# A change to a kernel

A Trainium2 kernel in Tile. Each change is traced through the code before it is run; then its result is given, and at the end why.

## The inputs

From the reference program:

~~~python
kernel_name = 'mk_decoder_preln_d1_seqx_r4_e81e9e'
~~~

The reference program's inputs, by name, type and shape:

~~~text
x: float32 [16, 256, 256]
ctx_1024: float32 [16, 256, 256]
L0_attn_W_qkv: float32 [16, 256, 48]
L0_attn_W_out: float32 [16, 16, 256]
L0_xattn_ifgate_w: float32 [16, 768]
L0_xattn_ifgate_b: float32 [16]
L0_xattn_outnorm_w: float32 [256]
L0_ffn_router_w: float32 [256, 8]
L0_ffn_router_b: float32 [8]
L0_ffn_expert_up: float32 [8, 1024, 256]
L0_ffn_expert_down: float32 [8, 256, 1024]
~~~

## The kernel

This version passes the check below. Parts that the changes do not touch are left out, as marked.

~~~python
import math
from contextlib import ExitStack
import numpy as np
import concourse.bass as bass
import concourse.tile as tile
from concourse import mybir
from concourse.bass_utils import run_bass_kernel_spmd
from concourse.masks import make_identity
from concourse._compat import with_exitstack
F32 = mybir.dt.float32
I32 = mybir.dt.int32
SP = mybir.EngineType.SP
AF = mybir.ActivationFunctionType
ALU = mybir.AluOpType
AX = mybir.AxisListType
PSUM = bass.MemoryType.PSUM
P = 128
B, S, D = 16, 256, 256
NA, HA = 16, 16
NQ = NA // 4
NX, HX = 8, 32
E, FF = 8, 1024
SC = S // P
DC = D // P
FC = FF // P
GB = 8
# ... lines 27 to 33 stand in the diff
BACKEND_EPS = 5e-5
@with_exitstack
def decoder_layer(
    ctx: ExitStack,
    tc: tile.TileContext,
    x: bass.AP,
    cx: bass.AP,
    wqkv: bass.AP,
    wout: bass.AP,
    wgate: bass.AP,
    bgate: bass.AP,
    onorm: bass.AP,
    wrout: bass.AP,
    brout: bass.AP,
    wup: bass.AP,
    wdown: bass.AP,
    out: bass.AP,
):
# ... lines 52 to 57 stand in the diff
        for b in range(GB):
            nc.sync.dma_start(out=xg[:, b], in_=x[g * GB + b].rearrange("(c p) d -> p c d", p=P))
        xs.append(xg)
    def xtile(b, c):
# ... lines 62 to 69 stand in the diff
    nc.gpsimd.affine_select(
        out=upto, in_=ones, compare_op=ALU.is_ge, fill=0.0, base=0, pattern=[[1, P]], channel_multiplier=-1
    )
    mask_a = const.tile([P, S], F32, name="mask_a")
    nc.gpsimd.memset(mask_a, 0.0)
    nc.gpsimd.affine_select(
# ... lines 76 to 87 stand in the diff
        out=before, in_=before, compare_op=ALU.is_ge, fill=0.0, base=-1,
        pattern=[[1, E], [-1, E]], channel_multiplier=0,
# ... lines 90 to 102 stand in the diff
    wrout_sb = const.tile([P, DC, E], F32, name="wrout_sb")
# ... lines 104 to 116 stand in the diff
        nc.gpsimd.iota(i, pattern=pattern, base=base, channel_multiplier=by_partition)
        f = const.tile(shape, F32, name=name)
        nc.gpsimd.tensor_copy(f, i)
        return f
    regions = counted([P, E], [[B * S, E]], 0, 0, "regions")
# ... lines 122 to 143 stand in the diff
        for dc in range(DC):
            for c in range(SC):
                nc.tensor.transpose(ps[:, dc, c * P : (c + 1) * P], src(c, dc), ident)
        return ps
    with ExitStack() as mixers:
        att = mixers.enter_context(tc.tile_pool(name="att", bufs=2))
        big = mixers.enter_context(tc.tile_pool(name="big", bufs=1))
        ps_t = mixers.enter_context(tc.tile_pool(name="ps_t", bufs=2, space=PSUM))
        ps_s = mixers.enter_context(tc.tile_pool(name="ps_s", bufs=6, space=PSUM))
        wv_sb = big.tile([P, DC, NA * HA], F32, tag="wv_sb", name="wv_sb")
# ... lines 154 to 165 stand in the diff
        own = const.tile([P, P // NA], F32, name="own")
        nc.vector.tensor_reduce(own, ident.rearrange("p (i l) -> p i l", l=NA), AX.X, ALU.add)
        wq = const.tile([P, SC, NA], F32, name="wq")
        for c in range(SC):
            wsel = big.tile([P, NA, P // NA], F32, tag="wsel", name="wsel")
            nc.vector.tensor_tensor(
                wsel, ps.rearrange("p (n c i) -> p c n i", n=NA, c=SC)[:, c],
                own[:, None, :].to_broadcast([P, NA, P // NA]), ALU.mult,
            )
            nc.vector.tensor_reduce(wq[:, c, :], wsel, AX.X, ALU.add)
        vs, mxs = [], []
        for i in range(2):
            v = big.tile([P, SC, NA, HP], F32, tag=f"v{i}", name=f"v{i}")
# ... lines 179 to 212 stand in the diff
            if half == 0:
                seq[b][name] = att.tile([P, NQ, S], F32, tag=name, name=name)
            ps = ps_t.tile([P, 2, S], F32, tag="t", name=f"ps_{name}")
            for i in range(2):
                n = (2 * half + i) * 4
                for dc in range(DC):
                    nc.tensor.matmul(
                        ps[:, i, :],
                        lhsT=wqk_sb[:, dc, j, n : n + 4, :].rearrange("p n h -> p (n h)"),
                        rhs=xnt[:, dc, :],
                        start=dc == 0,
                        stop=dc == DC - 1,
                    )
            dst = seq[b][name][:, 2 * half : 2 * half + 2, :]
            if j == 0:
                nc.scalar.copy(dst, ps)
            else:
                nc.scalar.activation(dst, ps, AF.Identity, bias=extra[:, 0:1])
        def project_v(b):
            xnt = seq[b]["xnt"]
            ps = ps_t.tile([P, SC, D], F32, tag="t", name="ps_v")
            for c in range(SC):
                for dc in range(DC):
                    nc.tensor.matmul(
                        ps[:, c, :], lhsT=xnt[:, dc, c * P : (c + 1) * P], rhs=wv_sb[:, dc, :],
                        start=dc == 0, stop=dc == DC - 1,
                    )
# ... lines 240 to 245 stand in the diff
            ps = [ps_s.tile([P, 3 * P], F32, tag="s", name="ps_s") for _ in range(4)]
            for h in range(4):
                nc.tensor.matmul(
                    ps[h][:, :S], lhsT=qt[rows(h), quad, P:], rhs=kt[rows(h), quad, :], start=True, stop=True
                )
            for h in range(4):
                nc.tensor.matmul(
                    ps[h][:, S:], lhsT=qt[rows(h), quad, :P], rhs=kt[rows(h), quad, :P], start=True, stop=True
                )
# ... lines 255 to 281 stand in the diff
                nc.tensor.matmul(
                    ps[h][:, :S], lhsT=kt[rows(h), quad, :P], rhs=qa[rows(h), :], start=True, stop=True
                )
            for h in range(4):
                nc.tensor.matmul(
# ... lines 287 to 303 stand in the diff
                    pa[rows(h), :], lhsT=v[:, 0, 4 * quad + h, :], rhs=p[:, h, :S], start=True, stop=False,
                    tile_position=(0, HP * h), skip_group_check=True,
# ... lines 306 to 312 stand in the diff
            del quads[k]
        def by_token(b):
            avt = seq[b]["avt"]
            for c in range(SC):
                ps = ps_t.tile([P, NA, HP], F32, tag="t", name="ps_o")
                for quad in range(NQ):
                    nc.tensor.transpose(
                        ps[:, 4 * quad : 4 * quad + 4, :].rearrange("p n h -> p (n h)"),
                        avt[:, quad, c * P : (c + 1) * P], ident,
                    )
                rs = att.tile([P, NA], F32, tag="rs", name="rs")
                nc.vector.reciprocal(rs, ps[:, :, HA])
                nc.vector.tensor_tensor(rs, rs, wq[:, c, :], ALU.mult)
                nc.vector.tensor_tensor(
                    avs[b // GB][:, c, :, b % GB, :].rearrange("p h n -> p n h"),
                    ps[:, :, :HA], rs[:, :, None].to_broadcast([P, NA, HA]), ALU.mult,
                )
            del seq[b]
# ... lines 331 to 337 stand in the diff
                        nc.tensor.transpose(
                            ps[:, h, :], av[:, c, h0 + h, :, :].rearrange("p b n -> p (b n)"), ident
                        )
                    nc.scalar.copy(
                        o[:, :, :, h0 : h0 + 4].rearrange("p i l h -> p h i l"),
                        ps.rearrange("p h (i l) -> p h i l", l=NA),
                    )
                for i0 in range(0, 8, 4):
                    for sc in range(SC):
                        ps = ps_t.tile([P, 4, GB, NA], F32, tag="t", name="ps_x")
                        for i in range(4):
                            nc.tensor.transpose(
                                ps[:, i].rearrange("p b n -> p (b n)"),
                                o[:, i0 + i, sc * 8 : sc * 8 + 8, :].rearrange("p l h -> p (l h)"),
                                ident,
                            )
# ... lines 354 to 531 stand in the diff
                if done % GB == 0 and part == 0:
                    avs[done // GB] = big.tile([P, SC, HA, GB, NA], F32, tag="av", name="av")
                values(k - 4)
                if part == NQ - 1:
                    by_token(done)
                    if done % GB == GB - 1:
# ... lines 538 to 587 stand in the diff
    NBLK = (2 * B * S + E * (TB - 1)) // TB
    ROW = D + E + 1
    tokens = B * S
# ... lines 591 to 597 stand in the diff
    table = dram.tile([E * REGION + TB, ROW], F32, tag="table", name="table")
    acc = dram.tile([tokens + TB, D], F32, tag="acc", name="acc")
    for b in range(B):
        nc.sync.dma_start(
            out=acc[b * S : (b + 1) * S].rearrange("(c p) d -> p c d", p=P), in_=xs[b // GB][:, b % GB]
        )
    pad = moe.tile([P, SUB, ROW], F32, tag="pad", name="pad")
    nc.gpsimd.memset(pad, 0.0)
    nc.gpsimd.iota(
        pad[:, :, D + E :].bitcast(I32), pattern=[[P, SUB], [0, 1]], base=tokens, channel_multiplier=1
    )
    nc.sync.dma_start(out=acc[tokens:].rearrange("(c p) d -> p c d", p=P), in_=pad[:, :, :D])
    nc.sync.dma_start(out=table[E * REGION :].rearrange("(c p) d -> p c d", p=P), in_=pad)
    rows = moe.tile([P, NT, ROW], F32, tag="rows", name="rows")
    nc.gpsimd.iota(
        rows[:, :, D + E :].bitcast(I32), pattern=[[P, NT], [0, 1]], base=0, channel_multiplier=1
    )
    logit = moe.tile([P, NT, E], F32, tag="logit", name="logit")
    for b in range(B):
# ... lines 617 to 623 stand in the diff
        nc.scalar.copy(xt, ps)
        pe = ps_u.tile([E, S], F32, tag="u", name="ps_e")
        for dc in range(DC):
            nc.tensor.matmul(pe, lhsT=wrout_sb[:, dc, :], rhs=xt[:, dc, :], start=dc == 0, stop=dc == DC - 1)
        le = hpool.tile([E, S], F32, tag="le", name="le")
        nc.vector.tensor_copy(le, pe)
        pl = ps_d.tile([P, SC, E], F32, tag="d", name="ps_l")
        for c in range(SC):
            nc.tensor.transpose(pl[:, c, :], le[:, c * P : (c + 1) * P], ident[:E, :E])
        nc.vector.tensor_tensor(
            logit[:, b * SC : (b + 1) * SC, :], pl, brout_sb[:, None, :].to_broadcast([P, SC, E]), ALU.add
        )
    red = moe.tile([P, NT], F32, tag="red", name="red")
    nc.vector.tensor_reduce(red, logit, AX.X, ALU.max)
    nc.vector.tensor_tensor(logit, logit, red[:, :, None].to_broadcast([P, NT, E]), ALU.subtract)
    nc.scalar.activation(logit, logit, AF.Exp)
    nc.vector.tensor_reduce(red, logit, AX.X, ALU.add)
    nc.vector.reciprocal(red, red)
    prob = moe.tile([P, NT, E], F32, tag="prob", name="prob")
    nc.vector.tensor_tensor(prob, logit, red[:, :, None].to_broadcast([P, NT, E]), ALU.mult)
    other = prob[:, :, None, :].to_broadcast([P, NT, E, E])
    self_ = prob[:, :, :, None].to_broadcast([P, NT, E, E])
# ... lines 646 to 650 left out
    nc.vector.tensor_tensor(
        eqf, eqf, before.rearrange("p e k -> p (e k)")[:, None, :].to_broadcast([P, NT, E * E]), ALU.mult
    )
    nc.vector.tensor_tensor(gt, gt, eq, ALU.add)
    rank = moe.tile([P, NT, E], F32, tag="rank", name="rank")
    nc.vector.tensor_reduce(rank, gt, AX.X, ALU.add)
    nc.vector.scalar_tensor_tensor(rows[:, :, D : D + E], rank, 2.0, prob, ALU.is_lt, ALU.mult)
# ... lines 658 to 661 left out
    nc.tensor.matmul(inner.rearrange("p t e -> p (t e)"), lhsT=upto, rhs=selv, start=True, stop=True)
    total = ps_u.tile([P, NT, E], F32, tag="u", name="ps_tot")
    nc.tensor.matmul(total.rearrange("p t e -> p (t e)"), lhsT=ones, rhs=selv, start=True, stop=True)
    sums = [moe.tile([P, NT, E], F32, tag=f"sums{i}", name=f"sums{i}") for i in range(2)]
    nc.vector.tensor_copy(sums[0], total)
    sh = 1
    while sh < NT:
        nc.vector.tensor_copy(sums[1][:, :sh], sums[0][:, :sh])
        nc.vector.tensor_add(sums[1][:, sh:], sums[0][:, sh:], sums[0][:, : NT - sh])
# ... lines 671 to 705 left out
    sh = 1
# ... lines 707 to 714 left out
    shape = [P, NBLK, E]
    one = moe.tile(shape, F32, tag="one", name="one")
    tmp = moe.tile(shape, F32, tag="tmp", name="tmp")
    at = blocks[:, :, None].to_broadcast(shape)
# ... lines 719 to 762 left out
        ps = transposed(ps_t, lambda c, dc: r[:, c, dc * P : (dc + 1) * P])
# ... lines 764 to 808 left out
):
    import concourse.bacc as bacc
    wqkv = np.asarray(L0_attn_W_qkv).reshape(NA, DC, P, 3, HA).transpose(2, 1, 3, 0, 4)
    wgate = np.asarray(L0_xattn_ifgate_w).reshape(2 * NX, 3 * DC, P).transpose(2, 1, 0)
# ... lines 813 to 829 left out
    args = [
        nc.dram_tensor(k, v.shape, mybir.dt.from_np(v.dtype), kind="ExternalInput").ap() for k, v in arrays.items()
    ]
    args.append(nc.dram_tensor("out_x", (B, S, D), F32, kind="ExternalOutput").ap())
# ... lines 834 to 837 left out
~~~

## The check

Each version is built for the chip and then run in the instruction-level simulator with its race detector on. The run must end, and the outputs must be finite and agree with the reference within bounds. A version can fail by a data race, a semaphore race, a deadlock, NaN or inf, wrong values, a read of memory that it has not written, or a refusal by the build. The simulator fills memory that was never written with NaN and refuses most reads of bytes that still belong to an earlier tile. Tile gives a tile its slot at its first write; tiles of one tag take their slots in the order in which the code first writes them, while other ready work may be reordered; a deadlock over slots is found when the kernel is built.

## Change 1, to the kernel above

~~~diff
--- before.py
+++ after.py
@@ -27,7 +27,7 @@
 UB = 4
 TB = 256
 HP = 32
-LAG = 2
+PB = 3
 CAP = 15.0
 LN_EPS = 1e-5
 NORM_EPS = 1e-6
@@ -52,6 +52,8 @@
     nc = tc.nc
     const = ctx.enter_context(tc.tile_pool(name="const", bufs=1))
     xpool = ctx.enter_context(tc.tile_pool(name="x", bufs=1))
+    dram = ctx.enter_context(tc.tile_pool(name="dram", bufs=1, space=bass.MemoryType.DRAM))
+    nc.scalar.preload_act_table_set("natural_log_exp_and_others")
     xs = []
     for g in range(B // GB):
         xg = xpool.tile([P, GB, SC, D], F32, tag=f"x{g}", name=f"x{g}")
@@ -62,8 +64,6 @@
         return xs[b // GB][:, b % GB, c, :]
     ident = const.tile([P, P], F32, name="ident")
     make_identity(nc, ident)
-    negid = const.tile([UB * NX, UB * NX], F32, name="negid")
-    nc.vector.tensor_scalar(negid, ident[: UB * NX, : UB * NX], -1.0, None, ALU.mult)
     ones = const.tile([P, P], F32, name="ones")
     nc.gpsimd.memset(ones, 1.0)
     upto = const.tile([P, P], F32, name="upto")
@@ -76,12 +76,6 @@
         out=mask_a[:, P:], in_=mask_a[:, P:], compare_op=ALU.is_ge, fill=-1e10, base=0,
         pattern=[[-1, P]], channel_multiplier=1,
     )
-    mask_x = const.tile([P, 2 * P], F32, name="mask_x")
-    nc.gpsimd.memset(mask_x, 0.0)
-    nc.gpsimd.affine_select(
-        out=mask_x[:, :P], in_=mask_x[:, :P], compare_op=ALU.is_ge, fill=-1e30, base=0,
-        pattern=[[1, P]], channel_multiplier=-1,
-    )
     before = const.tile([P, E, E], F32, name="before")
     nc.gpsimd.memset(before, 1.0)
     nc.gpsimd.affine_select(
@@ -90,13 +84,6 @@
     )
     extra = const.tile([P, 1], F32, name="extra")
     nc.vector.tensor_reduce(extra, ident.rearrange("p (g h) -> p g h", h=HP)[:, :, HA], AX.X, ALU.add)
-    wout_sb = const.tile([P, 2, D], F32, name="wout_sb")
-    nc.sync.dma_start(out=wout_sb, in_=wout.rearrange("n h d -> (n h) d").rearrange("(c p) d -> p c d", p=P))
-    wgate_sb = const.tile([P, 3 * DC, 2 * NX], F32, name="wgate_sb")
-    nc.sync.dma_start(out=wgate_sb, in_=wgate)
-    nc.vector.tensor_add(wgate_sb[:, DC : 2 * DC, :], wgate_sb[:, DC : 2 * DC, :], wgate_sb[:, 2 * DC :, :])
-    bgate_sb = const.tile([P, 2 * NX], F32, name="bgate_sb")
-    nc.sync.dma_start(out=bgate_sb, in_=bgate.partition_broadcast(P))
     gain = const.tile([P, D], F32, name="gain")
     nc.sync.dma_start(out=gain, in_=onorm.partition_broadcast(P))
     nc.vector.tensor_scalar(gain, gain, 1.0, None, ALU.add)
@@ -104,13 +91,7 @@
     nc.sync.dma_start(out=wrout_sb, in_=wrout.rearrange("(c p) e -> p c e", p=P))
     brout_sb = const.tile([P, E], F32, name="brout_sb")
     nc.sync.dma_start(out=brout_sb, in_=brout.partition_broadcast(P))
-    ROWS = UB * NX
-    cums = []
-    for i in range(2):
-        cm = const.tile([ROWS, P + S], F32, name=f"cum{i}")
-        nc.vector.memset(cm[:, :P], -3.0e38)
-        cums.append(cm)
-    mean3 = const.tile([P, B * SC], F32, name="mean3")
+    mv3 = const.tile([P, B * SC, 2], F32, name="mv3")
     rstd3 = const.tile([P, B * SC], F32, name="rstd3")
     def counted(shape, pattern, base, by_partition, name):
         i = const.tile(shape, I32, name=f"{name}_i")
@@ -122,22 +103,18 @@
     numbers = counted([P, TB // P, E], [[P, TB // P], [0, E]], 0, 1, "numbers")
     thresholds = counted([P, B * S // TB], [[TB, B * S // TB]], 0, 0, "thresholds")
     blocks = counted([P, (2 * B * S + E * (TB - 1)) // TB], [[1, (2 * B * S + E * (TB - 1)) // TB]], 0, 0, "blocks")
-    def layer_norm_stats(pool, tiles, mean, rstd, tag):
-        n = len(tiles)
-        mv = pool.tile([P, n, 2], F32, tag=f"mv_{tag}", name="mv")
-        for i, t in enumerate(tiles):
+    def statistics(pool, b, mv, rstd):
+        for c in range(SC):
             st = pool.tile([P, 6], F32, tag="st", name="st", bufs=4)
-            nc.vector.bn_stats(st, t)
-            nc.vector.bn_aggr(mv[:, i, :], st)
-        nc.vector.tensor_copy(mean, mv[:, :, 0])
+            nc.vector.bn_stats(st, xtile(b, c))
+            nc.vector.bn_aggr(mv[:, c, :], st)
         nc.vector.tensor_scalar(rstd, mv[:, :, 1], LN_EPS, None, ALU.add)
-        nc.vector.reciprocal(rstd, rstd)
-        nc.scalar.activation(rstd, rstd, AF.Sqrt)
-    def normalized(xn, b, mean, rstd, i0):
+        nc.scalar.activation(rstd, rstd, AF.Ln)
+        nc.scalar.activation(rstd, rstd, AF.Exp, scale=-0.5)
+    def normalized(xn, b, mv, rstd):
         for c in range(SC):
-            nc.vector.tensor_scalar(
-                xn[:, c, :], xtile(b, c), mean[:, i0 + c : i0 + c + 1], rstd[:, i0 + c : i0 + c + 1],
-                ALU.subtract, ALU.mult,
+            nc.gpsimd.tensor_scalar(
+                xn[:, c, :], xtile(b, c), mv[:, c, 0:1], rstd[:, c : c + 1], ALU.subtract, ALU.mult
             )
     def transposed(pool, src):
         ps = pool.tile([P, DC, S], F32, tag="t", name="ps_t")
@@ -154,12 +131,14 @@
         nc.sync.dma_start(out=wv_sb, in_=wqkv[:, :, 2 * D :])
         wqk_sb = big.tile([P, DC, 2, NA, HP], F32, tag="wqk_sb", name="wqk_sb")
         nc.gpsimd.memset(wqk_sb, 0.0)
-        wqk_in = big.tile([P, DC, 2 * NA * HA], F32, tag="o", name="wqk_in")
+        wqk_in = att.tile([P, DC, 2 * NA * HA], F32, tag="mb", name="wqk_in")
         nc.sync.dma_start(out=wqk_in, in_=wqkv[:, :, : 2 * D])
         for dc in range(DC):
             nc.gpsimd.tensor_copy(
                 wqk_sb[:, dc, :, :, :HA], wqk_in[:, dc].rearrange("p (j n h) -> p j n h", j=2, h=HA)
             )
+        wout_sb = att.tile([P, 2, D], F32, tag="xn", name="wout_sb", bufs=3)
+        nc.sync.dma_start(out=wout_sb, in_=wout.rearrange("n h d -> (n h) d").rearrange("(c p) d -> p c d", p=P))
         ps = ps_t.tile([P, D], F32, tag="t", name="ps_wsum")
         for c in range(2):
             nc.tensor.matmul(ps, lhsT=ones, rhs=wout_sb[:, c, :], start=c == 0, stop=c == 1)
@@ -179,34 +158,24 @@
             nc.gpsimd.memset(v, 0.0)
             nc.gpsimd.memset(v[:, :, :, HA : HA + 1], 1.0)
             vs.append(v)
-        for i in range(3):
+        for i in range(2):
             m = big.tile([P, SC, 4, HP], F32, tag=f"mxs{i}", name=f"mxs{i}")
             nc.gpsimd.memset(m, 0.0)
             mxs.append(m)
         seq, quads = {}, {}
-        mv1 = big.tile([P, B * SC, 2], F32, tag="mv1", name="mv1")
-        rstd1 = big.tile([P, B * SC], F32, tag="rstd1", name="rstd1")
-        def moments(b):
-            for c in range(SC):
-                st = att.tile([P, 6], F32, tag="st", name="st", bufs=4)
-                nc.vector.bn_stats(st, xtile(b, c))
-                nc.vector.bn_aggr(mv1[:, b * SC + c, :], st)
-        def deviations(b0, b1):
-            part = slice(b0 * SC, b1 * SC)
-            nc.vector.tensor_scalar(rstd1[:, part], mv1[:, part, 1], LN_EPS, None, ALU.add)
-            nc.vector.reciprocal(rstd1[:, part], rstd1[:, part])
-            nc.scalar.activation(rstd1[:, part], rstd1[:, part], AF.Sqrt)
         def start1(b):
-            xn = att.tile([P, SC, D], F32, tag="xn", name="xn")
-            for c in range(SC):
-                nc.gpsimd.tensor_scalar(
-                    xn[:, c, :], xtile(b, c), mv1[:, b * SC + c, 0:1], rstd1[:, b * SC + c : b * SC + c + 1],
-                    ALU.subtract, ALU.mult,
-                )
+            mv = att.tile([P, SC, 2], F32, tag="mv1", name="mv1")
+            rstd = att.tile([P, SC], F32, tag="rstd1", name="rstd1")
+            statistics(att, b, mv, rstd)
+            xn = att.tile([P, SC, D], F32, tag="xn", name="xn", bufs=3)
+            normalized(xn, b, mv, rstd)
+            seq[b] = {"xn": xn}
+        def turn1(b):
+            xn = seq[b]["xn"]
             ps = transposed(ps_t, lambda c, dc: xn[:, c, dc * P : (dc + 1) * P])
-            xnt = att.tile([P, DC, S], F32, tag="xnt", name="xnt")
+            xnt = att.tile([P, DC, S], F32, tag="xnt", name="xnt", bufs=1)
             nc.scalar.copy(xnt, ps)
-            seq[b] = {"xnt": xnt}
+            seq[b]["xnt"] = xnt
         def project(b, half, name):
             xnt = seq[b]["xnt"]
             j = ("qt", "kt").index(name)
@@ -240,6 +209,12 @@
             nc.scalar.copy(vs[b % 2][:, :, :, :HA], ps.rearrange("p c (n h) -> p c n h", n=NA))
         def rows(h):
             return slice(HP * h, HP * h + HP)
+        def diagonals(p):
+            for block in (p[:, :, :P], p[:, :, S:]):
+                nc.gpsimd.affine_select(
+                    out=block, in_=block, compare_op=ALU.is_ge, fill=0.0, base=0,
+                    pattern=[[0, 4], [1, P]], channel_multiplier=-1,
+                )
         def maxima(k):
             b, quad = divmod(k, NQ)
             qt, kt = seq[b]["qt"], seq[b]["kt"]
@@ -255,27 +230,27 @@
             for h in range(4):
                 for c, part in ((1, slice(0, S)), (0, slice(S, 3 * P))):
                     n = part.stop - part.start
-                    masked = att.tile([P, S], F32, tag="masked", name="masked")
+                    masked = att.tile([P, S], F32, tag="masked", name="masked", bufs=1)
                     nc.vector.tensor_tensor_reduce(
                         out=masked[:, :n], in0=ps[h][:, part], in1=mask_a[:, S - n :], scale=-1.0, scalar=3.0e38,
-                        op0=ALU.add, op1=ALU.min, accum_out=mxs[k % 3][:, c, h, HA : HA + 1],
+                        op0=ALU.add, op1=ALU.min, accum_out=mxs[k % 2][:, c, h, HA : HA + 1],
                     )
             quads[k] = {}
         def queries(k):
             b, quad = divmod(k, NQ)
-            mx = mxs[k % 3]
+            mx = mxs[k % 2]
             ps = ps_t.tile([P, S], F32, tag="t", name="ps_mx")
             for c in range(SC):
                 nc.tensor.transpose(
                     ps[:, c * P : (c + 1) * P], mx[:, c].rearrange("p n h -> p (n h)"), ident
                 )
-            qa = att.tile([P, S], F32, tag="qa", name="qa", bufs=3)
+            qa = att.tile([P, S], F32, tag="qa", name="qa", bufs=2)
             nc.vector.tensor_tensor(qa, ps, seq[b]["qt"][:, quad, :], ALU.add)
             quads[k]["qa"] = qa
         def weights(k):
             b, quad = divmod(k, NQ)
             kt, qa = seq[b]["kt"], quads[k]["qa"]
-            p = att.tile([P, 4, 4 * P], F32, tag="p", name="p", bufs=3)
+            p = att.tile([P, 4, 3 * P], F32, tag="p", name="p", bufs=PB)
             quads[k]["p"] = p
             ps = [ps_s.tile([P, 3 * P], F32, tag="s", name="ps_st") for _ in range(4)]
             for h in range(4):
@@ -287,17 +262,13 @@
                     ps[h][:, S:], lhsT=kt[rows(h), quad, P:], rhs=qa[rows(h), P:], start=True, stop=True
                 )
             for h in range(4):
-                nc.scalar.activation(p[:, h, : 3 * P], ps[h], AF.Exp, scale=1.0 / math.sqrt(HA))
-            diag = p.rearrange("p h (c q) -> p (h c) q", c=2)[:, :, :P]
-            nc.gpsimd.affine_select(
-                out=diag, in_=diag, compare_op=ALU.is_ge, fill=0.0, base=0,
-                pattern=[[0, 8], [1, P]], channel_multiplier=-1,
-            )
+                nc.scalar.activation(p[:, h, :], ps[h], AF.Exp, scale=1.0 / math.sqrt(HA))
+            diagonals(p)
         def values(k):
             b, quad = divmod(k, NQ)
             p, v = quads[k]["p"], vs[b % 2]
             if quad == 0:
-                seq[b]["avt"] = att.tile([P, NQ, S], F32, tag="avt", name="avt")
+                seq[b]["avt"] = att.tile([P, NQ, S], F32, tag="avt", name="avt", bufs=1)
             pa = ps_t.tile([P, S], F32, tag="t", name="ps_av")
             for h in range(4):
                 nc.tensor.matmul(
@@ -306,7 +277,7 @@
                 )
             for h in range(4):
                 nc.tensor.matmul(
-                    pa[rows(h), P:], lhsT=v[:, 1, 4 * quad + h, :], rhs=p[:, h, S : 3 * P], start=False, stop=True,
+                    pa[rows(h), P:], lhsT=v[:, 1, 4 * quad + h, :], rhs=p[:, h, S:], start=False, stop=True,
                     tile_position=(0, HP * h), skip_group_check=True,
                 )
             nc.scalar.copy(seq[b]["avt"][:, quad, :], pa)
@@ -331,7 +302,7 @@
         def reorder(g):
             av = avs[g]
             for c in range(SC):
-                o = big.tile([P, P // NA, NA, HA], F32, tag="o", name="o")
+                o = att.tile([P, P // NA, NA, HA], F32, tag="mb", name="o")
                 for h0 in range(0, HA, 4):
                     ps = ps_t.tile([P, 4, P], F32, tag="t", name="ps_o")
                     for h in range(4):
@@ -354,178 +325,219 @@
                         at = c * 8 + i0
                         dst = xs[g][:, :, sc, :].rearrange("p b (n i) -> p b n i", i=NA)[:, :, :, at : at + 4]
                         nc.vector.tensor_tensor(dst, ps.rearrange("p i b n -> p b n i"), dst, ALU.add)
-        J = SC * UB
-        N = J * NX
-        half = UB * NX
+        wg = big.tile([P, 2 * DC, 2, HP], F32, tag="wg", name="wg")
+        nc.gpsimd.memset(wg, 0.0)
+        wg_in = big.tile([P, 3 * DC, 2 * NX], F32, tag="wg_in", name="wg_in")
+        nc.sync.dma_start(out=wg_in, in_=wgate)
+        nc.vector.tensor_add(wg_in[:, DC : 2 * DC, :], wg_in[:, DC : 2 * DC, :], wg_in[:, 2 * DC :, :])
+        nc.vector.tensor_copy(
+            wg[:, :, :, :NX], wg_in[:, : 2 * DC, :].rearrange("p k (i n) -> p k i n", i=2)
+        )
+        bg = big.tile([P, 2], F32, tag="bg", name="bg")
+        nc.gpsimd.memset(bg, 0.0)
+        for j in range(UB):
+            nc.sync.dma_start(out=bg[HP * j : HP * j + NX, :], in_=bgate.rearrange("(i n) -> n i", i=2))
+        nc.vector.tensor_scalar(bg, bg, 2.0 / CAP, None, ALU.mult)
+        less_cap = big.tile([P, 1], F32, tag="less_cap", name="less_cap")
+        nc.gpsimd.memset(less_cap, -CAP)
+        sumcol = big.tile([P, HP], F32, tag="sumcol", name="sumcol")
+        nc.gpsimd.memset(sumcol, 0.0)
+        nc.gpsimd.memset(sumcol[:, :1], 1.0)
+        mix, unit = {}, {}
+        def load2(b):
+            cin = att.tile([P, SC, D], F32, tag="cin", name="cin", bufs=UB + 2)
+            nc.sync.dma_start(out=cin, in_=cx[b].rearrange("(c p) d -> p c d", p=P))
+            mix[b] = {"cin": cin}
+        def start2(b):
+            mv = att.tile([P, SC, 2], F32, tag="mv2", name="mv2")
+            rstd = att.tile([P, SC], F32, tag="rstd2", name="rstd2")
+            statistics(att, b, mv, rstd)
+            xn = att.tile([P, SC, D], F32, tag="xn", name="xn2", bufs=3)
+            normalized(xn, b, mv, rstd)
+            mix[b]["xn"] = xn
+        def turn2(b):
+            m = mix[b]
+            m["qt"] = att.tile([P, DC, S], F32, tag="qt2", name="qt2", bufs=UB + 1)
+            m["ct"] = att.tile([P, DC, S], F32, tag="ct2", name="ct2", bufs=UB + 1)
+            ps = transposed(ps_t, lambda c, dc: m["cin"][:, c, dc * P : (dc + 1) * P])
+            nc.vector.tensor_copy(m["ct"], ps)
+            ps = transposed(ps_t, lambda c, dc: m["xn"][:, c, dc * P : (dc + 1) * P])
+            nc.scalar.copy(m["qt"], ps)
         def gates(u):
-            b0 = u * UB
-            cxe = big.tile([P, UB, SC, NX, HX + 1], F32, tag="cxe", name="cxe")
-            nc.gpsimd.memset(cxe[:, :, :, :, HX : HX + 1], 1.0)
-            mean = big.tile([P, UB * SC], F32, tag="mean2", name="mean2")
-            rstd = big.tile([P, UB * SC], F32, tag="rstd2", name="rstd2")
-            layer_norm_stats(
-                big, [xtile(b0 + b, c) for b in range(UB) for c in range(SC)], mean, rstd, "2"
+            pg = ps_t.tile([P, 2, S], F32, tag="t", name="ps_g")
+            for i in range(2):
+                for k in range(2 * DC):
+                    for j in range(UB):
+                        m = mix[u * UB + j]
+                        nc.tensor.matmul(
+                            pg[rows(j), i, :], lhsT=wg[:, k, i, :], rhs=m["qt" if k < DC else "ct"][:, k % DC, :],
+                            start=k == 0, stop=k == 2 * DC - 1, tile_position=(0, HP * j), skip_group_check=True,
+                        )
+            r = big.tile([P, 2, S], F32, tag="r", name="r")
+            for i in range(2):
+                nc.scalar.activation(r[:, i, :], pg[:, i, :], AF.Exp, bias=bg[:, i : i + 1], scale=2.0 / CAP)
+            nc.vector.tensor_scalar(r, r, 1.0, None, ALU.add)
+            nc.vector.reciprocal(r, r)
+            nl = r[:, 1, :]
+            nc.scalar.activation(nl, nl, AF.Exp, bias=less_cap[:, 0:1], scale=2.0 * CAP)
+            nc.scalar.activation(nl, nl, AF.Ln, bias=1.0)
+            cs = big.tile([P, S], F32, tag="cs", name="cs")
+            nc.vector.tensor_tensor_scan(cs, ones[:, :1].to_broadcast([P, S]), nl, 0.0, ALU.mult, ALU.add)
+            a = big.tile([P, S], F32, tag="a", name="a")
+            nc.vector.scalar_tensor_tensor(a, r[:, 0, :], -2.0 * CAP, cs, ALU.mult, ALU.add)
+            mm = big.tile([P, S], F32, tag="mm", name="mm")
+            nc.vector.tensor_tensor_scan(mm, a, a, -3.0e38, ALU.max, ALU.max)
+            scratch = dram.tile([UB, NX, S], F32, tag=f"mm{u}", name=f"mm{u}")
+            for j in range(UB):
+                nc.sync.dma_start(out=scratch[j], in_=mm[HP * j : HP * j + NX, :])
+            nc.vector.tensor_tensor(cs, cs, mm, ALU.subtract)
+            ps = ps_t.tile([P, 2, SC, P], F32, tag="t", name="ps_g2")
+            for i, rowed in enumerate((a, cs)):
+                for c in range(SC):
+                    nc.tensor.transpose(ps[:, i, c, :], rowed[:, c * P : (c + 1) * P], ident)
+            at = att.tile([P, SC, P], F32, tag="at", name="at")
+            nc.vector.tensor_copy(at, ps[:, 0])
+            em = att.tile([P, SC, P], F32, tag="em", name="em")
+            nc.scalar.activation(em, ps[:, 1], AF.Exp, bias=less_cap[:, 0:1])
+            nc.vector.tensor_scalar(em, em, BACKEND_EPS, None, ALU.add)
+            unit[u] = at, em, scratch
+        def maxima2(b):
+            mb = att.tile([P, NX, S], F32, tag="mb", name="mb")
+            nc.sync.dma_start(out=mb, in_=unit[b // UB][2][b % UB].partition_broadcast(P))
+            mix[b]["mb"] = mb
+            mix[b]["d"], mix[b]["ht"] = {}, {}
+        def decay(b, dc):
+            at, mb = unit[b // UB][0], mix[b]["mb"]
+            d = att.tile([P, 4, 3 * P], F32, tag="d", name="d", bufs=PB)
+            for h in range(4):
+                n = 4 * dc + h
+                row = HP * (b % UB) + n
+                nc.scalar.activation(d[:, h, :S], mb[:, n, :], AF.Exp, bias=at[:, 0, row : row + 1], scale=-1.0)
+                nc.scalar.activation(d[:, h, S:], mb[:, n, P:], AF.Exp, bias=at[:, 1, row : row + 1], scale=-1.0)
+            diagonals(d)
+            mix[b]["d"][dc] = d
+        def scores2(b, dc):
+            m, d = mix[b], mix[b]["d"][dc]
+            ps = [ps_s.tile([P, 3 * P], F32, tag="s", name="ps_sc") for _ in range(4)]
+            for h in range(4):
+                nc.tensor.matmul(
+                    ps[h][:, :S], lhsT=m["ct"][rows(h), dc, :P], rhs=m["qt"][rows(h), dc, :], start=True, stop=True
+                )
+            for h in range(4):
+                nc.tensor.matmul(
+                    ps[h][:, S:], lhsT=m["ct"][rows(h), dc, P:], rhs=m["qt"][rows(h), dc, P:],
+                    start=True, stop=True,
+                )
+            for h in range(4):
+                nc.vector.scalar_tensor_tensor(
+                    d[:, h, :], ps[h], 1.0 / math.sqrt(HX), d[:, h, :], ALU.mult, ALU.mult
+                )
+        def values2(b, dc):
+            m = mix[b]
+            cin, d = m["cin"], m["d"].pop(dc)
+            m["ht"][dc] = att.tile([P, 2, S], F32, tag="ht", name="ht", bufs=3)
+            ps = ps_t.tile([P, 2, S], F32, tag="t", name="ps_h")
+            for i in range(2):
+                for c in range(SC):
+                    for h in range(4):
+                        n = 4 * dc + h
+                        nc.tensor.matmul(
+                            ps[rows(h), i, c * P :],
+                            lhsT=cin[:, c, n * HX : (n + 1) * HX] if i == 0 else sumcol,
+                            rhs=d[:, h, :S] if c == 0 else d[:, h, S:],
+                            start=c == 0, stop=c == SC - 1, tile_position=(0, HP * h), skip_group_check=True,
+                        )
+            nc.scalar.copy(m["ht"][dc], ps)
+        def finish(b):
+            m, ht = mix[b], mix[b]["ht"]
+            em = unit[b // UB][1]
+            pd = ps_t.tile([P, SC, DC, P], F32, tag="t", name="ps_d")
+            ps = ps_t.tile([P, SC, DC, P], F32, tag="t", name="ps_hn")
+            for i, out in ((1, pd), (0, ps)):
+                for c in range(SC):
+                    for dc in range(DC):
+                        nc.tensor.transpose(out[:, c, dc, :], ht[dc][:, i, c * P : (c + 1) * P], ident)
+            total = pd.rearrange("p c d (h r) -> p c d h r", r=HP)[:, :, :, :, 0]
+            shape = [P, SC, DC, 4]
+            den = att.tile(shape, F32, tag="den", name="den")
+            nc.scalar.activation(den, total, AF.Abs)
+            row = HP * (b % UB)
+            nc.vector.scalar_tensor_tensor(
+                den, den, BACKEND_EPS, em[:, :, row : row + NX].rearrange("p c (d h) -> p c d h", d=DC),
+                ALU.add, ALU.max,
             )
-            qt = big.tile([P, DC, UB, S], F32, tag="qt2", name="qt2")
-            ct = big.tile([P, DC, UB, S], F32, tag="ct2", name="ct2")
-            for b in range(UB):
-                xn = att.tile([P, SC, D], F32, tag="xn", name="xn2")
-                normalized(xn, b0 + b, mean, rstd, b * SC)
-                ps = transposed(ps_t, lambda c, dc: xn[:, c, dc * P : (dc + 1) * P])
-                nc.scalar.copy(qt[:, :, b, :], ps)
-                cin = att.tile([P, SC, D], F32, tag="cin", name="cin")
-                nc.sync.dma_start(out=cin, in_=cx[b0 + b].rearrange("(c p) d -> p c d", p=P))
-                nc.gpsimd.tensor_copy(cxe[:, b, :, :, :HX], cin.rearrange("p c (n h) -> p c n h", n=NX))
-                ps = transposed(ps_t, lambda c, dc: cin[:, c, dc * P : (dc + 1) * P])
-                nc.vector.tensor_copy(ct[:, :, b, :], ps)
-            pg = ps_t.tile([P, J, 2 * NX], F32, tag="t", name="ps_g")
-            for c in range(SC):
-                for b in range(UB):
-                    for k in range(2 * DC):
-                        src = (qt if k < DC else ct)[:, k % DC, b, c * P : (c + 1) * P]
-                        nc.tensor.matmul(
-                            pg[:, c * UB + b, :], lhsT=src, rhs=wgate_sb[:, k, :],
-                            start=k == 0, stop=k == 2 * DC - 1,
-                        )
-            gate = big.tile([P, J, 2 * NX], F32, tag="gate", name="gate")
-            nc.vector.tensor_tensor(gate, pg, bgate_sb[:, None, :].to_broadcast([P, J, 2 * NX]), ALU.add)
-            nc.scalar.activation(gate, gate, AF.Tanh, scale=1.0 / CAP)
-            nl = big.tile([P, J, NX], F32, tag="nl", name="nl")
-            nc.scalar.activation(nl, gate[:, :, NX:], AF.Exp, scale=-CAP)
-            nc.scalar.activation(nl, nl, AF.Ln, bias=1.0)
-            nlf = nl.rearrange("p j n -> p (j n)")
-            pc = ps_t.tile([P, N], F32, tag="t", name="ps_c")
-            nc.tensor.matmul(pc[:, :half], lhsT=upto, rhs=nlf[:, :half], start=True, stop=True)
-            nc.tensor.matmul(pc[:, half:], lhsT=ones, rhs=nlf[:, :half], start=True, stop=False)
-            nc.tensor.matmul(pc[:, half:], lhsT=upto, rhs=nlf[:, half:], start=False, stop=True)
-            cs = big.tile([P, N], F32, tag="cs", name="cs")
-            nc.vector.tensor_copy(cs, pc)
-            a = big.tile([P, N], F32, tag="a", name="a")
+            nc.vector.scalar_tensor_tensor(den, den, NORM_EPS, den, ALU.mult, ALU.mult)
+            flat = ps.rearrange("p c d (h x) -> p (c d h) x", x=HX)
+            sq = att.tile([P, SC * NX, HX], F32, tag="sq", name="sq", bufs=1)
+            nc.scalar.activation(sq, flat, AF.Square)
+            g = att.tile([P, SC * NX], F32, tag="g", name="g")
+            nc.vector.tensor_reduce(g, sq, AX.X, ALU.add)
             nc.vector.scalar_tensor_tensor(
-                a.rearrange("p (j n) -> p j n", n=NX), gate[:, :, :NX], CAP,
-                cs.rearrange("p (j n) -> p j n", n=NX), ALU.mult, ALU.add,
+                g, g, 1.0 / HX, den.rearrange("p c d h -> p (c d h)"), ALU.mult, ALU.add
             )
-            pm = ps_t.tile([ROWS, S], F32, tag="t", name="ps_m")
-            for c in range(SC):
-                nc.tensor.transpose(pm[:, c * P : (c + 1) * P], a[:, c * half : (c + 1) * half], ident)
-            nc.vector.tensor_copy(cums[0][:, P:], pm)
-            now, nxt = cums
-            sh = 1
-            while sh < S:
-                nc.vector.tensor_max(nxt[:, P:], now[:, P:], now[:, P - sh : P - sh + S])
-                now, nxt = nxt, now
-                sh *= 2
-            pb = ps_t.tile([P, N], F32, tag="t", name="ps_mb")
-            for c in range(SC):
-                nc.tensor.transpose(
-                    pb[:, c * half : (c + 1) * half], now[:, P + c * P : P + (c + 1) * P], ident[:ROWS, :ROWS]
-                )
-            em = big.tile([P, N], F32, tag="em", name="em")
-            nc.vector.tensor_tensor(em, cs, pb, ALU.subtract)
-            nc.scalar.activation(em, em, AF.Exp)
-            o = big.tile([P, J, NX, HX + 1], F32, tag="o2", name="o2")
-            return qt, ct, cxe, a, now, em, o
-        def mix(b, dc, unit):
-            qt, ct, cxe, a, now, _, o = unit
-            d = att.tile([P, 4, 3 * P], F32, tag="s", name="d", bufs=LAG + 1)
-            for pair in range(2):
-                ps = ps_t.tile([P, 2, S], F32, tag="t", name="ps_negm")
-                for e in range(2):
-                    r = b * NX + 4 * dc + 2 * pair + e
-                    nc.tensor.matmul(
-                        ps[:, e, :],
-                        lhsT=negid[:, r : r + 1].to_broadcast([ROWS, P]),
-                        rhs=now[:, P:],
-                        start=True,
-                        stop=True,
-                    )
-                for e in range(2):
-                    h = 2 * pair + e
-                    r = b * NX + 4 * dc + h
-                    nc.vector.scalar_tensor_tensor(
-                        d[:, h, :S], ps[:, e, :], a[:, r : r + 1], mask_x, ALU.add, ALU.add
-                    )
-                    nc.vector.scalar_tensor_tensor(
-                        d[:, h, S:], ps[:, e, P:], a[:, half + r : half + r + 1], mask_x[:, :P],
-                        ALU.add, ALU.add,
-                    )
-            nc.scalar.activation(d, d, AF.Exp)
-            for h in range(4):
-                row = slice(32 * h, 32 * h + 32)
-                ps = ps_s.tile([P, 3 * P], F32, tag="s", name="ps_sc")
-                nc.tensor.matmul(
-                    ps[:, :S], lhsT=ct[row, dc, b, :P], rhs=qt[row, dc, b, :], start=True, stop=True
-                )
-                nc.tensor.matmul(
-                    ps[:, S:], lhsT=ct[row, dc, b, P:], rhs=qt[row, dc, b, P:], start=True, stop=True
-                )
-                nc.vector.scalar_tensor_tensor(
-                    d[:, h, :], ps, 1.0 / math.sqrt(HX), d[:, h, :], ALU.mult, ALU.mult
-                )
-            def apply():
-                pa = ps_t.tile([P, SC, 4, HX + 1], F32, tag="t", name="ps_h")
-                for h in range(4):
-                    n = 4 * dc + h
-                    nc.tensor.matmul(
-                        pa[:, 0, h, :], lhsT=d[:, h, :P], rhs=cxe[:, b, 0, n, :], start=True, stop=True
-                    )
-                    nc.tensor.matmul(
-                        pa[:, 1, h, :], lhsT=d[:, h, P:S], rhs=cxe[:, b, 0, n, :], start=True, stop=False
-                    )
-                    nc.tensor.matmul(
-                        pa[:, 1, h, :], lhsT=d[:, h, S:], rhs=cxe[:, b, 1, n, :], start=False, stop=True
-                    )
-                for c in range(SC):
-                    nc.scalar.copy(o[:, c * UB + b, 4 * dc : 4 * dc + 4, :], pa[:, c])
-            return apply
-        def finish(u, unit):
-            b0 = u * UB
-            em, o = unit[-2:]
-            of = o.rearrange("p j n h -> p (j n) h")
-            rden = big.tile([P, N], F32, tag="rden", name="rden")
-            nc.scalar.activation(rden, of[:, :, HX], AF.Abs)
-            nc.vector.tensor_max(rden, rden, em)
-            nc.vector.tensor_scalar(rden, rden, BACKEND_EPS, None, ALU.add)
-            nc.vector.reciprocal(rden, rden)
-            hn = big.tile([P, N, HX], F32, tag="o", name="hn")
-            nc.vector.tensor_tensor(hn, of[:, :, :HX], rden[:, :, None].to_broadcast([P, N, HX]), ALU.mult)
-            sq = of[:, :, :HX]
-            nc.scalar.activation(sq, hn, AF.Square)
-            r = big.tile([P, N], F32, tag="r", name="r")
-            nc.vector.tensor_reduce(r, sq, AX.X, ALU.add)
-            nc.vector.tensor_scalar(r, r, 1.0 / HX, NORM_EPS, ALU.mult, ALU.add)
-            nc.vector.reciprocal(r, r)
-            nc.scalar.activation(r, r, AF.Sqrt)
-            nc.vector.tensor_tensor(hn, hn, r[:, :, None].to_broadcast([P, N, HX]), ALU.mult)
-            hj = hn.rearrange("p (j n) h -> p j (n h)", n=NX)
-            nc.gpsimd.tensor_tensor(hj, hj, gain[:, None, :].to_broadcast([P, J, D]), ALU.mult)
-            bg = b0 % GB
-            for c in range(SC):
-                dst = xs[b0 // GB][:, bg : bg + UB, c, :]
-                nc.gpsimd.tensor_tensor(dst, dst, hj[:, c * UB : (c + 1) * UB, :], ALU.add)
-            i3 = slice(b0 * SC, (b0 + UB) * SC)
-            layer_norm_stats(
-                big, [xtile(b0 + b, c) for b in range(UB) for c in range(SC)], mean3[:, i3], rstd3[:, i3], "2"
-            )
-        avs, units, waiting = {}, {}, []
-        def run(step=None):
-            if step is not None:
-                waiting.append(step)
-            if waiting and (step is None or len(waiting) > LAG):
-                waiting.pop(0)()
+            nc.scalar.activation(g, g, AF.Ln)
+            nc.scalar.activation(g, g, AF.Exp, scale=-0.5)
+            nc.vector.tensor_tensor(sq, flat, g[:, :, None].to_broadcast([P, SC * NX, HX]), ALU.mult)
+            hn = sq.rearrange("p (c n) x -> p c (n x)", c=SC)
+            nc.gpsimd.tensor_tensor(hn, hn, gain[:, None, :].to_broadcast([P, SC, D]), ALU.mult)
+            dst = xs[b // GB][:, b % GB]
+            nc.gpsimd.tensor_tensor(dst, dst, hn, ALU.add)
+            del mix[b]
+        def after(b):
+            statistics(att, b, mv3[:, b * SC : (b + 1) * SC], rstd3[:, b * SC : (b + 1) * SC])
+        def mixing(group):
+            b0, b1 = group * GB, (group + 1) * GB
+            steps = []
+            def add(f, *args):
+                steps.append(lambda: f(*args))
+            for b in range(b0, b0 + UB):
+                add(load2, b)
+            add(start2, b0)
+            for b in range(b0, b0 + UB):
+                if b + 1 < b0 + UB:
+                    add(start2, b + 1)
+                add(turn2, b)
+            add(gates, b0 // UB)
+            halves = [(b, dc) for b in range(b0, b1) for dc in range(DC)]
+            n = len(halves)
+            ready = b0 + UB
+            for i in range(n + 5):
+                if i < n:
+                    b, dc = halves[i]
+                    if dc == 0:
+                        add(maxima2, b)
+                    add(decay, b, dc)
+                if 0 <= i - 1 < n:
+                    add(scores2, *halves[i - 1])
+                if 0 <= i - 2 < n:
+                    add(values2, *halves[i - 2])
+                if 0 <= i - 3 < n and halves[i - 3][1] == DC - 1:
+                    add(finish, halves[i - 3][0])
+                if 0 <= i - 4 < n and halves[i - 4][1] == DC - 1:
+                    add(after, halves[i - 4][0])
+                j, part = divmod(i, 2)
+                if part == 0 and j < UB:
+                    add(load2, ready + j)
+                    add(start2, ready + j)
+                elif part and j < UB:
+                    add(turn2, ready + j)
+                    if j == UB - 1:
+                        add(gates, ready // UB)
+            return steps
+        avs = {}
         def attend_next(k):
             b, quad = divmod(k, NQ)
             if k < B * NQ:
                 maxima(k)
-            half = b + 1 < B and quad in (1, 2)
+            ahead = b + 1 < B and quad in (1, 2)
             if b + 1 < B:
                 if quad == 0:
-                    start1(b + 1)
-                elif half:
+                    turn1(b + 1)
+                elif ahead:
                     project(b + 1, quad - 1, "qt")
             if 0 <= k - 2 < B * NQ:
                 weights(k - 2)
-            if half:
+            if ahead:
                 project(b + 1, quad - 1, "kt")
             if 0 <= k - 4 < B * NQ:
                 done, part = divmod(k - 4, NQ)
@@ -538,50 +550,29 @@
                         reorder(done // GB)
             if b + 1 < B and quad == NQ - 1:
                 project_v(b + 1)
-            if k < NQ:
-                for i in range(2 + k * (B - 2) // NQ, 2 + (k + 1) * (B - 2) // NQ):
-                    moments(i)
-                if k == NQ - 1:
-                    deviations(2, B)
+            if quad == NQ - 2 and b + 2 < B:
+                start1(b + 2)
             if 0 <= k - 1 < B * NQ:
                 queries(k - 1)
-        def mix_next(u, k):
-            run(mix(k // DC, k % DC, units[u]))
         for b in range(2):
-            moments(b)
-            deviations(b, b + 1)
-        start1(0)
+            start1(b)
+        turn1(0)
         for i in range(2):
             project(0, i, "qt")
             project(0, i, "kt")
         project_v(0)
-        n_group = GB * NQ
-        k = 0
-        while k < n_group + 4:
+        last = B * NQ + 4
+        for k in range(GB * NQ + 4):
             attend_next(k)
-            k += 1
-        for u in range(GB // UB):
-            units[u] = gates(u)
-            for _ in range(4):
-                attend_next(k)
-                k += 1
-            for i in range(UB * DC):
-                mix_next(u, i)
-                attend_next(k)
-                k += 1
-            while waiting:
-                run()
-            finish(u, units[u])
-        while k < B * NQ + 4:
+        steps = mixing(0)
+        total_steps = len(steps)
+        k0 = GB * NQ + 4
+        for k in range(k0, last):
             attend_next(k)
-            k += 1
-        for u in range(GB // UB, B // UB):
-            units[u] = gates(u)
-            for i in range(UB * DC):
-                mix_next(u, i)
-            while waiting:
-                run()
-            finish(u, units[u])
+            while steps and len(steps) * (last - k0) > total_steps * (last - 1 - k):
+                steps.pop(0)()
+        for step in mixing(1):
+            step()
     NT = B * SC
     SUB = TB // P
     REGION = B * S
@@ -591,7 +582,6 @@
     wpool = ctx.enter_context(tc.tile_pool(name="w", bufs=3))
     moe = ctx.enter_context(tc.tile_pool(name="moe", bufs=1))
     hpool = ctx.enter_context(tc.tile_pool(name="h", bufs=2))
-    dram = ctx.enter_context(tc.tile_pool(name="dram", bufs=1, space=bass.MemoryType.DRAM))
     ps_t = ctx.enter_context(tc.tile_pool(name="ps_t2", bufs=2, space=PSUM))
     ps_u = ctx.enter_context(tc.tile_pool(name="ps_u", bufs=3, space=PSUM))
     ps_d = ctx.enter_context(tc.tile_pool(name="ps_d", bufs=3, space=PSUM))
@@ -617,7 +607,7 @@
         for c in range(SC):
             i = b * SC + c
             nc.vector.tensor_scalar(
-                rows[:, i, :D], xtile(b, c), mean3[:, i : i + 1], rstd3[:, i : i + 1], ALU.subtract, ALU.mult
+                rows[:, i, :D], xtile(b, c), mv3[:, i, 0:1], rstd3[:, i : i + 1], ALU.subtract, ALU.mult
             )
         ps = transposed(ps_t, lambda c, dc: rows[:, b * SC + c, dc * P : (dc + 1) * P])
         xt = hpool.tile([P, DC, S], F32, tag="xt", name="xt3")
~~~

### Trace

1. Hunks in order.
 - Constants: `LAG` goes, `PB = 3` arrives. The `dram` pool moves to the top and an activation table set is preloaded.
 - `negid`, `mask_x`, `wgate_sb`, `bgate_sb` and `cums` go. `mean3` becomes `mv3` `[P, 32, 2]`.
 - `statistics` uses Ln and Exp with scale -0.5. `normalized` moves to GpSimd.
 - `wqk_in` and `o` take tag `mb`. `wout_sb` takes tag `xn`, 3 slots.
 - `mxs` has two tiles. `xnt`, `avt` and `masked` have one slot, `qa` two. `p` narrows to `3 * P`.
 - The mixer is rewritten as `load2` … `after`, with `d`, `ht`, `cin`, `qt2`, `ct2`, `at`, `em` and a DRAM `scratch`.
 - The driver interleaves `mixing(0)` with attention. The MoE reads `mv3`.

2. Does `mxs` with two tiles lose data? Trip k writes `mxs[k % 2]` in `maxima(k)`. Its previous user was `queries(k-2)`, issued in trip k-1 through `queries(k - 1)`. Trip 2 writes tile 0, and `queries(0)` ran in trip 1. The read precedes the write in code, and Tile orders that pair.

3. Slots of `p`, `qa`, `xnt`, `avt`. Trip k allocates p(k-2) while p(k-3) and p(k-4) live, which makes 3. qa(k-1) is written after `weights(k - 2)` read qa(k-2), so two slots suffice. `turn1(b+1)` runs at quad 0 and its last reader `project_v(b+1)` at quad 3, before the next `turn1`. `by_token(b)` reads `avt` in the trip of its last `values`, before the next quad 0. These hold.

4. Tag `xn`. `start1(b+2)` at quad 2 is read by `turn1` two trips later. In `mixing`, `start2(b + 1)` precedes `turn2(b)`, so two mixer tiles and one attention tile live together: 3 slots. The list holds 13 + 85 = 98 steps over 32 trips (k = 36..67), about three per trip. Slots come from a free pool, so a third mixer tile takes the slot that the last `turn2` freed. No cycle forms.

5. Mixer slots.
 - `d`: decay i, scores i-1, values i-2, so 3.
 - `ht`: at i = 2b+4, `values2` writes half 2b+2 before `finish(b)` reads halves 2b and 2b+1, so 3.
 - `qt2`/`ct2` have 5: `turn2(b0+5)` at i=3 needs sequence 0, whose last score is half 1 at i=2.
 - `cin` has 6: `load2(b0+6)` at i=4 needs `values2` of half 1 at i=3.
 - `gates` of the second unit comes at i=7 and `maxima2(b0+4)` at i=8.
 - `mb` has 2: each ends with `decay(b, 1)`. `reorder(0)` runs at k=35, before the steps begin, and `reorder(1)` at k=67 finds at most one live `mb`.
 - At k=67 the pop condition is `len(steps) * 32 > 0`, so the list is emptied.

6. SBUF in bytes, with 32-byte padding.
 - const: about 5152. x: 32768.
 - att: mb 16384, xn 6144, xnt 2048, qt and kt 16384, masked 1024, qa 2048, p 18432, avt 4096, cin 12288, qt2 and ct2 20480, at and em 4096, d 18432, ht 6144, sq 2048, small tiles 768. Sum 130816.
 - big: wv 2048, wqk 8192, wsel 512, v 8192, mxs 2048, wg 1024, wg_in 384, small 192, r 2048, cs/a/mm 3072, av 16384. Sum 44096.
 - Total 212832, against 208 KiB = 212992. It fits by 160 bytes. The Trainium skill's SBUF page gives that figure as approximate, so the margin is thin. PSUM is 2 + 6 = 8 banks.

7. PSUM accumulation in `gates`. `pg[rows(j), i, :]` puts each j in its own quadrant. The i=0 group ends at k=3 before i=1 starts, so the clear by the second start, which the PSUM page says covers bank × quadrant, strikes a finished group. `values2` has the same shape: c=0 writes 256 columns, c=1 adds to the last 128 from `d[:, h, S:]`, and i=1 begins afterwards. The sums stay whole.

8. Gate algebra. r = 1/(1+exp(2g/CAP)), so CAP·tanh = CAP - 2·CAP·r. `nl` is exp(2·CAP·r - CAP), then Ln with bias 1: the same softplus(-f). `a` omits +CAP, and so does `mm`. Their difference is unchanged, and `em` restores it through `less_cap`. The pad rows of `wg` and `bg` are zeroed, giving r = 0.5, `nl` = ln 2 and `em` = 1: finite and written.

9. `finish`. The old form is (num/den)·rsqrt(mean((num/den)²)+eps), and the new is num·rsqrt(mean(num²)+eps·den²). These are equal. `den` = max(|n|+eps, em+eps) matches the old max plus eps. `sumcol` has one unit column, so the sum sits at r=0 of each 32-block, which `total` reads. Each vector instruction here has at most one PSUM input. The loop name `out` is local to `finish`.

10. Could the unmasked Exp in `decay` overflow? The removed `mask_x` added -1e30 first. Now key 127 against query 0 computes exp(a_127 - m_0), where cs grows by softplus(-f) per token. With f near 0 this is 127·0.693 = 88.0 plus the input gates' difference, beside fp32's limit of about 88.7. `affine_select` replaces those positions by 0.0 before `scores2` reads `d`, so no later product sees them. Whether an inf is stored meanwhile depends on the drawn gate bias, which is not printed. A strongly positive forget bias keeps it small. This remains open.

11. Memory between steps. `scratch` is written by four DMAs and read by `maxima2`; Tile tracks the DRAM tile. `bg` is memset, then loaded, then scaled. `mv3` and `rstd3` are filled by `after(b)` for all 16 sequences, since i runs to n+4 = 20 and half 15 is reached at i=19. The MoE reads come later.

12. Weighing. Slots, banks, algebra and producers all close. Two risks stay: 160 bytes of SBUF margin, and a transient inf in `decay`. The riskiest access is the pre-mask `d`, closed for the outputs by `diagonals(d)` ahead of `scores2`. The forecast is a pass, with inf on the way as the leading alternative.

Verdict before the run: it passes the check (chance of passing: 62 in 100).

### Result

The version passed the check. It also gave the right result on a Trainium2 chip.

## Why change 1 passed

A near version was refused by the build:

~~~text
ValueError: Not enough space for pool "big" with 45.0625 kb per partition, max_allocated=0 in MemoryType.SB. There was 33.0625 kb per partition left
  Pool allocated at kernel.py:127
  line 826, in kernel: decoder_layer(tc, *args)
~~~

From that version to this one (the hunks that bear on the fault; 4 others are left out):

~~~diff
--- before.py
+++ after.py
@@ -159,5 +159,5 @@
             nc.gpsimd.memset(v[:, :, :, HA : HA + 1], 1.0)
             vs.append(v)
-        for i in range(3):
+        for i in range(2):
             m = big.tile([P, SC, 4, HP], F32, tag=f"mxs{i}", name=f"mxs{i}")
             nc.gpsimd.memset(m, 0.0)
@@ -168,5 +168,5 @@
             rstd = att.tile([P, SC], F32, tag="rstd1", name="rstd1")
             statistics(att, b, mv, rstd)
-            xn = att.tile([P, SC, D], F32, tag="xn", name="xn")
+            xn = att.tile([P, SC, D], F32, tag="xn", name="xn", bufs=3)
             normalized(xn, b, mv, rstd)
             seq[b] = {"xn": xn}
@@ -174,5 +174,5 @@
             xn = seq[b]["xn"]
             ps = transposed(ps_t, lambda c, dc: xn[:, c, dc * P : (dc + 1) * P])
-            xnt = att.tile([P, DC, S], F32, tag="xnt", name="xnt")
+            xnt = att.tile([P, DC, S], F32, tag="xnt", name="xnt", bufs=1)
             nc.scalar.copy(xnt, ps)
             seq[b]["xnt"] = xnt
@@ -231,13 +231,13 @@
                 for c, part in ((1, slice(0, S)), (0, slice(S, 3 * P))):
                     n = part.stop - part.start
-                    masked = att.tile([P, S], F32, tag="masked", name="masked")
+                    masked = att.tile([P, S], F32, tag="masked", name="masked", bufs=1)
                     nc.vector.tensor_tensor_reduce(
                         out=masked[:, :n], in0=ps[h][:, part], in1=mask_a[:, S - n :], scale=-1.0, scalar=3.0e38,
-                        op0=ALU.add, op1=ALU.min, accum_out=mxs[k % 3][:, c, h, HA : HA + 1],
+                        op0=ALU.add, op1=ALU.min, accum_out=mxs[k % 2][:, c, h, HA : HA + 1],
                     )
             quads[k] = {}
         def queries(k):
             b, quad = divmod(k, NQ)
-            mx = mxs[k % 3]
+            mx = mxs[k % 2]
             ps = ps_t.tile([P, S], F32, tag="t", name="ps_mx")
             for c in range(SC):
@@ -245,5 +245,5 @@
                     ps[:, c * P : (c + 1) * P], mx[:, c].rearrange("p n h -> p (n h)"), ident
                 )
-            qa = att.tile([P, S], F32, tag="qa", name="qa", bufs=3)
+            qa = att.tile([P, S], F32, tag="qa", name="qa", bufs=2)
             nc.vector.tensor_tensor(qa, ps, seq[b]["qt"][:, quad, :], ALU.add)
             quads[k]["qa"] = qa
@@ -353,5 +353,5 @@
             rstd = att.tile([P, SC], F32, tag="rstd2", name="rstd2")
             statistics(att, b, mv, rstd)
-            xn = att.tile([P, SC, D], F32, tag="xn2", name="xn2")
+            xn = att.tile([P, SC, D], F32, tag="xn", name="xn2", bufs=3)
             normalized(xn, b, mv, rstd)
             mix[b]["xn"] = xn
@@ -379,6 +379,6 @@
             nc.vector.tensor_scalar(r, r, 1.0, None, ALU.add)
             nc.vector.reciprocal(r, r)
-            nl = big.tile([P, S], F32, tag="nl", name="nl")
-            nc.scalar.activation(nl, r[:, 1, :], AF.Exp, bias=less_cap[:, 0:1], scale=2.0 * CAP)
+            nl = r[:, 1, :]
+            nc.scalar.activation(nl, nl, AF.Exp, bias=less_cap[:, 0:1], scale=2.0 * CAP)
             nc.scalar.activation(nl, nl, AF.Ln, bias=1.0)
             cs = big.tile([P, S], F32, tag="cs", name="cs")
@@ -436,6 +436,5 @@
             m = mix[b]
             cin, d = m["cin"], m["d"].pop(dc)
-            if dc == 0:
-                m["ht"] = att.tile([P, DC, 2, S], F32, tag="ht", name="ht")
+            m["ht"][dc] = att.tile([P, 2, S], F32, tag="ht", name="ht", bufs=3)
             ps = ps_t.tile([P, 2, S], F32, tag="t", name="ps_h")
             for i in range(2):
@@ -470,5 +469,5 @@
             nc.vector.scalar_tensor_tensor(den, den, NORM_EPS, den, ALU.mult, ALU.mult)
             flat = ps.rearrange("p c d (h x) -> p (c d h) x", x=HX)
-            sq = att.tile([P, SC * NX, HX], F32, tag="sq", name="sq")
+            sq = att.tile([P, SC * NX, HX], F32, tag="sq", name="sq", bufs=1)
             nc.scalar.activation(sq, flat, AF.Square)
             g = att.tile([P, SC * NX], F32, tag="g", name="g")
~~~

The rule comes from the message: a pool is refused when its kilobytes per partition exceed what is left. The near version asked 45.0625 for `big` with 33.0625 left, exactly 12 KiB short.

The differing lines recover that amount. In `att`: sharing tag `xn` with three slots, instead of two each for `xn` and `xn2`, saves 2 KiB. `xnt` with `bufs=1` saves 2, `masked` 1, `qa` 1, `ht` (3 × 2 KiB instead of 2 × 4) 2, and `sq` 2, together 10 KiB. In `big`, the third `mxs` tile and the separate `nl` tile disappear, saving 1 KiB each. So `big` needs 43.0625 KiB and 43.0625 is left: no byte to spare.

The smaller counts still cover the live tiles. In trip k, `queries(k - 1)` reads `mxs[(k - 1) % 2]` before trip k+1 rewrites that tile. `finish` reads halves 2b and 2b+1 after `values2` wrote half 2b+2, so three `ht` slots suffice. `turn1` reads one attention `xn` beside at most two mixer tiles. `nl = r[:, 1, :]` is safe because the first Exp is the last reader of the old `r[:, 1, :]`; `a` takes only `r[:, 0, :]`.

The trace in hindsight. Step 6 decided it, by adding the space in bytes; steps 2 to 5 showed that the reduced slots suffice, except for the single slots of `masked` and `sq`, which they do not count. Step 6 is false in "It fits by 160 bytes". Its tile sums recount to 212832, and its 44096 for `big` is exactly 43.0625 KiB, but the 33.0625 KiB left in the message plus the 10 KiB saved in `att` make exactly 44096 bytes for `big`: margin 0. The usable total is therefore 160 bytes below the 212992 taken from the approximate 208 KiB of the SBUF page; where those bytes go is not printed. Step 12 repeats the false margin in "160 bytes of SBUF margin". Step 10 left open an inf in `decay` before masking: the passing check shows that no such inf harmed the outputs for the drawn inputs; other gate biases are not run.

To carry over. When a rewrite adds multi-slot tiles to nearly full SBUF, sum slots times padded bytes per tag and check that every reduced slot count covers its live tiles. Do not count the approximate 208 KiB as usable to the last byte.
